# A change to a kernel

A Trainium2 kernel in raw Bass. Each change is traced through the code before it is run; then its result is given, and at the end why.

## The inputs

From the reference program:

~~~python
kernel_name = 'mk_xattn_ffn_d2_seqx_r4_407cd9'
~~~

The reference program's inputs, by name, type and shape:

~~~text
x: float32 [2, 1024, 256]
ctx_1024: float32 [2, 77, 256]
L0_xattn_w_q: float32 [256, 256]
L0_xattn_w_kv: float32 [256, 32]
L0_xattn_w_concat: float32 [256, 256]
L0_ffn_router_w: float32 [8, 256]
L0_ffn_gate_w: float32 [8, 1024, 256]
L0_ffn_up_w: float32 [8, 1024, 256]
L0_ffn_down_w: float32 [8, 256, 1024]
L1_xattn_Wq: float32 [256, 256]
L1_xattn_bq: float32 [256]
L1_xattn_Wk: float32 [256, 256]
L1_xattn_bk: float32 [256]
L1_xattn_Wv: float32 [256, 256]
L1_xattn_bv: float32 [256]
L1_ffn_gate_w: float32 [8, 256]
L1_ffn_w1: float32 [8, 256, 256]
L1_ffn_w2: float32 [8, 256, 256]
L1_ffn_w3: float32 [8, 256, 256]
L1_ffn_w1s: float32 [1, 256, 256]
L1_ffn_w2s: float32 [1, 256, 256]
L1_ffn_w3s: float32 [1, 256, 256]
~~~

## The kernel

This version passes the check below. Parts that the changes do not touch are left out, as marked.

~~~python
import numpy as np
import concourse.bass as bass
from concourse import mybir
from contextlib import ExitStack
P = 128
D = 256
KC = D // P
BATCH, SEQ, NKEY = 2, 1024, 77
NT = BATCH * SEQ // P
GT = 4
NG = NT // GT
GW = GT * P
HEADS, DH = 16, 16
HG = 3
HU = 6
UK = HU * DH
UM = UK + HU
UW = HU * NKEY
KD = 72
NW = -(-UW // P)
# ... lines 21 to 23 left out
FIRST = [sum(BLOCKS_OF[:u]) for u in range(NU + 1)]
# ... lines 25 to 27 left out
SG = FIRST[HG]
POOLED = (2, 5, 6, 7)
KP = NKEY + 1
E = 8
FT = 256
# ... lines 33 to 35 left out
SPAN = (2, 2, 1, 2, 2, 1, 2, 1) * 3
T0 = len(SPAN)
PAIRS, SINGLES = SPAN.count(2), SPAN.count(1)
BLOCKS = 2 * PAIRS + SINGLES
assert BLOCKS == (NT * P * 2 + E * (P - 1)) // P and SINGLES > E
SLOT = [SPAN[:t].count(2) if SPAN[t] == 2 else PAIRS + SPAN[:t].count(1) for t in range(T0)]
COL = [2 * s if s < PAIRS else PAIRS + s for s in SLOT]
COLS = BLOCKS + BLOCKS % 2
# ... lines 44 to 47 left out
TOP = 2
YROWS = TOP * NT * P + ST * FT
F0, F1 = 1024, 256
G0 = F0 // (2 * P)
WB = 1024
NB0 = 6
EPS = 1e-5
class Count:
    def __init__(self, sem):
        self.sem, self.base, self.n, self.start = sem, 0, 0, 0
# ... lines 58 to 64 left out
        self.per, self.base, self.n = per, (i - first) * per + self.start, 0
    def leave(self, trips):
        assert self.n == self.per, (self.n, self.per)
        self.base, self.n = self.start + trips * self.per, 0
def build_program(nc, A):
# ... lines 70 to 73 left out
    with ctx:
        sem = lambda name: ctx.enter_context(nc.semaphore(name))
        xn_d = nc.dram_tensor("xn_d", [TOP * NT * P, D], f32).ap()
        xm_d = nc.dram_tensor("xm_d", [TOP * NT * P, D], f32).ap()
        y0_d = nc.dram_tensor("y0_d", [YROWS, D], f32).ap()
        y1_d = nc.dram_tensor("y1_d", [YROWS, D], f32).ap()
        out_d = A["out"]
# ... lines 81 to 86 stand in the diff
        rank_e = sb("rank_e", [P, NT, E])
        step_b = sb("step_b", [P, 2, E, E])
# ... lines 89 to 110 left out
        x_all = sb("x_all", [P, NT, D])
        lg = sb("lg", [P, NT, E])
        mhalf = sb("mhalf", [P, GT])
        xnb = sb("xnb", [P, NT, D])
# ... lines 115 to 122 left out
            d.update({k: sem(f"n{n}_{k}") for k in ("var", "rstd", "xn", "mm", "hi", "lo")})
# ... lines 124 to 127 left out
        keyed_rows.close()
# ... lines 129 to 137 stand in the diff
        top = sb("top", [P, 2, NT])
# ... lines 139 to 159 left out
        fnd = sb("fnd", [P, COLS])
        eid_f = sb("eid_f", [P, T0])
        eid = [sb(f"eid{n}", [1, T0], i32) for n in range(2)]
# ... lines 163 to 168 left out
        mw_t = sb("mw_t", [P, T0])
# ... lines 170 to 206 left out
        xr = sb("xr", [P, 2, 2, D])
        xe_hi, xe_lo = sb("xe_hi", [P, 2, KC, FT], f32r), sb("xe_lo", [P, 2, KC, FT], f32r)
        sg = sb("sg", [P, 2, 512])
        hf = sb("hf", [P, 2, 512])
        h_hi, h_lo = sb("h_hi", [P, G0, 2, FT], f32r), sb("h_lo", [P, G0, 2, FT], f32r)
        ye = sb("ye", [P, 2, 2, D])
        wr = sb("wr", [P, NB0, WB])
# ... lines 214 to 216 left out
        p1 = sb("p1", [P, 2, GT, KP], f32, t1)
# ... lines 218 to 221 left out
        ws32 = [ws_dg[:, 1, :, :], ws_u[:, :, :], ws_dg[:, 0, :, :]]
        t1.close()
        w_hi, w_lo = sb("w_hi", [P, NB0, WB], f32r), sb("w_lo", [P, NB0, WB], f32r)
        def shared_weights(w):
            return w[:, G0:NB0, :].rearrange("p b n -> p (b n)")[:, 0:3 * KC * D].rearrange("p (w c n) -> p w c n", w=3, c=KC)
        ws_hi, ws_lo = shared_weights(w_hi), shared_weights(w_lo)
        tb_lo = [na["t_hi"], na["t_lo"]]
        def shared_part(h, g):
            at = slice(0, 2) if g == NG - 1 else slice(2, 4)
            return h[:, at, :, :].rearrange("p q j n -> p q (j n)")
# ... lines 232 to 243 stand in the diff
            return wr[:, TOP * (g - 2) + c, :].rearrange("p (t d) -> p t d", d=D)
        ps = ctx.enter_context(nc.psum_tensor("ps", [P, 8, 512], f32))
        x_first, x_in, c_in, w_in0, wc_in, l1_in, ws_in = sem("x_first"), sem("x_in"), sem("c_in"), sem("w_in0"), sem("wc_in"), sem("l1_in"), sem("ws_in")
        ident_ok, const_ok = sem("ident_ok"), sem("const_ok")
# ... lines 248 to 250 left out
        ws0_hi, ws0_lo = sem("ws0_hi"), sem("ws0_lo")
# ... lines 252 to 256 left out
        cc_mm, x1_ok, xn_st, ht_mm = (sem(n) for n in ("cc_mm", "x1_ok", "xn_st", "ht_mm"))
        lg_mm, lg_ok = sem("lg_mm"), sem("lg_ok")
        rw_mm, rw_ok, nm0_ok, raw_mm, t32_ok = sem("rw_mm"), sem("rw_ok"), sem("nm0_ok"), sem("raw_mm"), sem("t32_ok")
        r0 = {k: sem(f"r_{k}") for k in ("sub", "exp", "msk", "mm", "hot", "inv", "eid", "tab", "top")}
        r1 = dict(r0)
        FIRST_ROUTE = dict(sub=2, exp=2, msk=2, mm=1, hot=2, inv=1, eid=1, tab=2, top=0)
        def at(r, k):
            return FIRST_ROUTE[k] if r is r1 else 0
        ws_ok, ws_mm, mw_ok = sem("ws_ok"), sem("ws_mm"), sem("mw_ok")
        lt_mm, lt_cp, st_mm, x2d_ok = sem("lt_mm"), sem("lt_cp"), sem("st_mm"), sem("x2d_ok")
        yl_in, x2_ok, x5_ok = [sem(f"yl_in{b}") for b in range(NG)], sem("x2_ok"), sem("x5_ok")
        l_max, l_exp, p1_mm, p1_ok, o1_mm, x3_ok, t1_ok, x3n_ok = (sem(n) for n in (
            "l_max", "l_exp", "p1_mm", "p1_ok", "o1_mm", "x3_ok", "t1_ok", "x3n_ok"))
        sgu_mm, ss_ok, shf_ok, sh_hi, sh_lo, sd_mm, so_ok, so_st = (sem(n) for n in (
            "sgu_mm", "ss_ok", "shf_ok", "sh_hi", "sh_lo", "sd_mm", "so_ok", "so_st"))
# ... lines 272 to 277 left out
        f0, f1 = ffn_sems(0), ffn_sems(1)
        x1_in, y1_st = [sem(f"x1_in{k}") for k in range(XRING)], [sem(f"y1_st{k}") for k in range(RING)]
        w_in = [sem(f"w_in_{b}") for b in range(NB0)]
        xs_ok = sem("xs_ok")
        wd_hi, wd_lo = sem("wd_hi"), sem("wd_lo")
        nm_ok = sem("nm_ok")
        passed = sem("passed")
        block = ctx.enter_context(nc.Block())
        def mm(out, w, x, start, stop):
            return nc.tensor.matmul(out, w, x, start=start, stop=stop, skip_group_check=True)
        def mm3(out, pairs):
            for n, (wh, wl, xh, xl) in enumerate(pairs):
                mm(out, wh, xh, n == 0, False)
                mm(out, wh, xl, False, False)
                last = mm(out, wl, xh, False, n == len(pairs) - 1)
            return last
        def mm3x(out, pairs):
            for n, (xh, xl, wh, wl) in enumerate(pairs):
                mm(out, xh, wh, n == 0, False)
                mm(out, xh, wl, False, False)
                last = mm(out, xl, wh, False, n == len(pairs) - 1)
            return last
        def chosen(r, k):
# ... lines 301 to 307 stand in the diff
            return 3 * (g % 2)
# ... lines 309 to 319 left out
        def rows(t, g):
            return t[ds(g * GW, GW), :].rearrange("(t p) d -> p t d", p=P)
# ... lines 322 to 324 left out
        def b_tile(a, n=E):
            return a.rearrange("p (t o) -> p t o", o=1).to_broadcast([P, a.shape[1], n])
# ... lines 327 to 379 left out
        def parted(t, b):
            return turns_w.index((t, b)) + 1
        def halves(t, half=None):
            return sum(SPAN[:t]) + (SPAN[t] if half is None else half + 1)
        def parts_of(t, k):
            return sum((2, G0)[SPAN[i] - 1] for i in range(t)) + k + 1
# ... lines 386 to 391 left out
        def moved(t):
            return 16 * sum(SPAN[k] for k in range(t % 2, t + 1, 2))
# ... lines 394 to 396 left out
        def _(sp):
# ... lines 398 to 406 left out
            sp.dma_start(wraw2[:, :, :], A["wc"]).then_inc(wc_in, 16)
            sp.dma_start(rw[:, :, :, :], A["rw"]).then_inc(wc_in, 16)
            for dst, name in ((w1k, "w1k"), (w1qT, "w1qT"), (w1v, "w1v")):
                sp.dma_start(dst[:, :, :], A[name]).then_inc(l1_in, 16)
# ... lines 411 to 416 stand in the diff
                sp.dma_start(rows(xn_d, g + NG), nb["x"][:, :, :]).then_inc(xn_st, 16)
            sp.wait_ge(r0["eid"], 1)
            def load0(t, b, e):
                if t:
                    sp.wait_ge(f0["w_lo"], parted(t - 1, b))
                sp.dma_start(wr[:, b, :], A["w0"][ds(e * (NB0 * P) + b * P, P), :]).then_inc(w_in[b], 16)
            expert = {}
            for t, b in turns_w:
# ... lines 425 to 453 stand in the diff
            for g in range(NG):
                load_y(y1_d, g, landed_late)
            for g in range(NG):
                sp.wait_ge(x5_ok, g + 1)
# ... lines 458 to 461 left out
        def _(pool):
            g = nc.gpsimd
            ch = Count(pool_ch)
            def link(ins):
                ins.then_inc(ch.sem, 1)
                pool.wait_ge(ch.sem, ch.up())
            def root(n, k):
                pool.wait_ge(n["var"], k + 1)
                alone(pool)
                rs = n["rs"][:, k % 2, :]
                link(g.tensor_scalar(rs, n["mv"][:, :, 1], EPS, None, ALU.add))
                g.tensor_tensor(rs, rs, mhalf[:, :], ALU.pow).then_inc(n["rstd"], 1)
# ... lines 474 to 479 stand in the diff
                            pattern=[[-1, HU], [0, NKEY]], channel_multiplier=1).then_inc(const_ok, 1)
            link(g.memset(bd[:, :], 1.0))
            link(g.affine_select(out=bd[:, :], in_=bd[:, :], compare_op=ALU.is_ge, fill=0.0, base=0,
                                 pattern=[[-DH, HU], [0, NKEY]], channel_multiplier=1))
            g.affine_select(out=bd[:, :], in_=bd[:, :], compare_op=ALU.is_ge, fill=0.0, base=DH - 1,
                            pattern=[[DH, HU], [0, NKEY]], channel_multiplier=-1).then_inc(const_ok, 1)
# ... lines 486 to 509 left out
            io = dict(allow_small_or_imprecise_dtypes=True)
# ... lines 511 to 518 left out
            g.iota(tile_b[:, 1, PAIRS:T0, :], pattern=[[-1, SINGLES], [0, E - 1]], base=SINGLES - 1, channel_multiplier=0, **io)
            g.iota(tile_b[:, 0, 0:PAIRS, :], pattern=[[2, PAIRS], [0, E - 1]], base=0, channel_multiplier=0, **io)
# ... lines 521 to 526 stand in the diff
                pool.wait_ge(rc_ok, u + 1)
# ... lines 528 to 580 left out
            for t in range(T0):
                if t + 2 < T0:
# ... lines 583 to 603 stand in the diff
                    ins = g.tensor_scalar(xnb[:, t, :], x_all[:, t, :], mv[:, q, j, 0:1], rs[:, q, j:j + 1], ALU.subtract, ALU.mult)
                ins.then_inc(x3n_ok, 1)
                pool.wait_ge(x3n_ok, 1)
                pool.wait_ge(r1["top"], at(r1, "top") + 2)
                for c in range(TOP):
                    if c:
                        pool.wait_ge(nb["mm"], KC * NG)
                    for j in range(GT):
# ... lines 612 to 623 stand in the diff
            last_rows()
            pool.wait_ge(r1["tab"], at(r1, "tab") + 1)
            pool.wait_ge(xn_st, 64 * NG)
# ... lines 627 to 648 left out
        def _(act):
            s = nc.scalar
            def copy(o, i):
                return s.activation(o, i, ACT.Copy)
# ... lines 653 to 700 left out
            def exponents(r, k):
                act.wait_ge(r["sub"], at(r, "sub") + k + 1)
                ts = chosen(r, k)
                s.activation(ex[:, ts, :], pr[:, ts, :], ACT.Exp).then_inc(r["exp"], 1)
# ... lines 705 to 782 left out
            def y0(t):
                if t >= 2:
                    act.wait_ge(f0["y_st"][t % 2], moved(t - 2))
                if t == 0:
                    act.wait_ge(mw_ok, 1)
                for half in range(SPAN[t]):
                    act.wait_ge(f0["d_mm"], halves(t, half))
                    s.activation(ye[:, t % 2, half, :], ps[:, 4 + half, 0:D], ACT.Copy,
                                 scale=mw_t[:, SLOT[t]:SLOT[t] + 1]).then_inc(f0["y_ok"], 1)
# ... lines 792 to 836 left out
            def turned_h_hi(t, k):
                act.wait_ge(ht_mm, 2 * SPAN[:t].count(1) + k + 1)
                copy(h_hi[:, k, :, :].rearrange("p c n -> p (c n)"), ps[:, (5, 6 + t % 2)[k], :]).then_inc(f0["h_hi"], 1)
            for b in range(NB0):
                w0_hi(0, b)
# ... lines 842 to 853 stand in the diff
                for c in range(KC):
                    act.wait_ge(na["mm"], KC * (NG + g) + c + 1)
                    copy(t1_32[:, g % 2, c, :], ps[:, 3 * (g % 2) + c, :]).then_inc(t1_ok, 1)
            def weigh(g):
                act.wait_ge(l_max, g + 1)
                if g >= 2:
                    act.wait_ge(p1_mm, g - 1)
                    act.wait_ge(x3_ok, GT * (g - 1))
                for j in range(GT):
                    s.activation(p1[:, g % 2, j, 0:NKEY], p1[:, g % 2, j, 0:NKEY], ACT.Exp,
                                 bias=m1[:, g % 2, j:j + 1], accum_out=den1[:, g % 2, j:j + 1]
                                 ).then_inc(l_exp, 1)
            def turned1(g):
                act.wait_ge(p1_mm, g + 1)
                if g >= 2:
                    act.wait_ge(o1_mm, GT * (g - 1))
                copy(pt1[:, g % 2, :, :].rearrange("p c n -> p (c n)"), ps[0:NKEY, 3 * (g % 2) + 2, :]).then_inc(p1_ok, 1)
            def raw_rows(g):
                if g >= 2:
                    act.wait_ge(lt_mm, NG + g - 1)
                for c in range(KC):
                    act.wait_ge(raw_mm, KC * (NG + g) + c + 1)
                    copy(t32[:, g % 2, c, :], ps[:, 6 + c, :]).then_inc(t32_ok, 1)
# ... lines 877 to 884 stand in the diff
                    act.wait_ge(lt_mm, NG + g + 1)
                for c in range(KC):
                    act.wait_ge(nb["mm"], KC * g + c + 1)
                    copy((tb_hi[:, g - 2, c, :] if g >= 2 else tn32[:, g, c, :]), ps[:, banks_turned(g) + c, :]).then_inc(nb["hi"], 1)
            def copy_logits1(g):
                act.wait_ge(lt_mm, NG + g + 1)
                if g >= 1:
                    act.wait_ge(lg_mm, NG + g)
                copy(lgT[:, :], ps[:, 6, 0:P]).then_inc(lt_cp, 1)
# ... lines 894 to 898 left out
            def shared_hi(g):
                for i in range(KC):
                    act.wait_ge(shf_ok, KC * g + i + 1)
                    if g == NG - 1:
                        act.wait_ge(f1["d_mm"], T0)
                    elif g >= 1:
                        act.wait_ge(sd_mm, 2 * g)
# ... lines 906 to 948 stand in the diff
                copy(w_hi[:, 2 * p + b, 0:n], wr[:, 2 * p + b, 0:n]).then_inc((f1["w_hi"], wd_hi)[b], 1)
# ... lines 950 to 1000 left out
        def _(dve):
            v = nc.vector
            ch = Count(dve_ch)
            def link(ins):
                ins.then_inc(ch.sem, 1)
                dve.wait_ge(ch.sem, ch.up())
            def sub(o, a, b):
                return v.tensor_tensor(o, a, b, ALU.subtract)
# ... lines 1009 to 1104 left out
                sub(pr[:, ts, :], lg[:, ts, :], b_tile(mx[:, ts])).then_inc(r["sub"], 1)
            def choose_first(r, k):
                ts = chosen(r, k)
                dve.wait_ge(r["sub"], at(r, "sub") + k + 1)
                link(v.scalar_tensor_tensor(key[:, ts, :], pr[:, ts, :], 0.0, rank_e[:, ts, :], ALU.is_equal, ALU.mult))
                link(v.tensor_reduce(mx[:, ts], key[:, ts, :], AX.X, ALU.max))
                link(v.tensor_tensor(oh[:, 0, ts, :], key[:, ts, :], b_tile(mx[:, ts]), ALU.is_equal))
# ... lines 1112 to 1121 left out
            def scores_of(r, k):
                ts = chosen(r, k)
                link(v.tensor_reduce(top[:, 0, ts], ex[:, ts, :], AX.X, ALU.add))
                link(v.reciprocal(top[:, 0, ts], top[:, 0, ts]))
                v.tensor_tensor(top[:, 1, ts], top[:, 1, ts], top[:, 0, ts], ALU.mult).then_inc(r["top"], 1)
# ... lines 1127 to 1136 left out
                                b_tile(nb["rs"][:, g % 2, :]), ALU.mult).then_inc(lg_ok, 1)
# ... lines 1138 to 1166 left out
            for b in range(SG * (NG + 2)):
# ... lines 1168 to 1226 left out
                if b == 7:
# ... lines 1228 to 1234 stand in the diff
                        v.tensor_scalar(w1qT[:, e, :], w1qT[:, e, :], wq_mean[:, e:e + 1], D ** -0.5, ALU.subtract, ALU.mult)
                        v.tensor_copy(bq_rep[:, e, :], bq[:, e:e + 1].to_broadcast([P, P]))
# ... lines 1237 to 1259 left out
                v.tensor_scalar(eid[n][:, :], eid_f[0:1, :], -float(E - 1), None, ALU.add).then_inc(r["eid"], 1)
# ... lines 1261 to 1315 left out
            v.scalar_tensor_tensor(nm1[:, 0, :], nb["mv"][:, :, 0], -1.0, nb["rs"][:, (NG - 1) % 2, :], ALU.mult, ALU.mult
                                   ).then_inc(nm0_ok, 1)
# ... lines 1318 to 1335 left out
            def pair0(t):
# ... lines 1337 to 1358 left out
                x_lo0(t + 1)
# ... lines 1360 to 1365 stand in the diff
                    dve.wait_ge(f0["silu"], G0 * t + q + 1)
                    v.tensor_tensor(hf[:, q // 2, (q % 2) * FT:(q % 2 + 1) * FT], ps[:, (0, 2, 1, 3)[q], FT:2 * FT],
                                    sg[:, q // 2, (q % 2) * FT:(q % 2 + 1) * FT], ALU.mult).then_inc(f0["h_mul"], 1)
                    if q < 2:
                        w0_lo(t, 4 + q)
                    if q == 2:
                        turned_h_lo(t, 0)
                        if on:
# ... lines 1374 to 1379 stand in the diff
            for b in range(2, NB0):
                w0_lo(0, b)
                if b == NB0 - 2:
                    x_lo0(0)
# ... lines 1384 to 1423 stand in the diff
                dve.wait_ge(st_mm, g + 1)
                dve.wait_ge(na["rstd"], NG + g + 1)
                if g >= 2:
# ... lines 1427 to 1433 stand in the diff
            def residual1(g):
# ... lines 1435 to 1441 left out
            def normed_lo(g):
                for c in range(KC):
                    dve.wait_ge(nb["hi"], KC * g + c + 1)
                    sub(tb_lo[g - 2][:, c, :], ps[:, banks_turned(g) + c, :], tb_hi[:, g - 2, c, :]).then_inc(nb["lo"], 1)
            def keep_logits1(g):
# ... lines 1447 to 1453 stand in the diff
                    if g >= 1:
                        dve.wait_ge(sh_lo, KC * (g - 1) + i + 1)
                    v.tensor_tensor(hfs[:, i, :], ps[:, bank_shared(g, i, 1), :], sgs[:, i, :], ALU.mult).then_inc(shf_ok, 1)
            def shared_lo(g):
                for i in range(KC):
                    dve.wait_ge(sh_hi, KC * g + i + 1)
                    sub(shared_part(h_lo, g)[:, i, :], hfs[:, i, :], shared_part(h_hi, g)[:, i, :]).then_inc(sh_lo, 1)
            def add_shared(g, halves_=range(2)):
                for h in halves_:
# ... lines 1463 to 1513 stand in the diff
                n = SPAN[t] * P
                dve.wait_ge(f1["xt_hi"], t + 1)
                sub(xe_lo[:, t % 2, :, 0:n], ps[:, 6 + t % 2, 0:KC * n].rearrange("p (c n) -> p c n", c=KC),
# ... lines 1517 to 1570 left out
        def _(pe):
# ... lines 1572 to 1585 left out
            def block_rows(b):
                pe.wait_ge(ctx_ok, 1)
                for j in range(NW):
                    at, w = (b * NW + j) * DH, min(P, UW - P * j)
                    for c in range(KC):
                        ins = mm(ps[0:w, 1 + 3 * b, at:at + DH], ctx_rep[:, c, b, P * j:P * j + w], wkv[:, c, DH:2 * DH],
                                 c == 0, c == KC - 1)
# ... lines 1593 to 1599 stand in the diff
                                 c == 0, c == KC - 1)
# ... lines 1601 to 1663 left out
            def idle_products1(k):
                for _ in range(k):
                    mm(ps[:, 5, :], xe_hi[:, 0, 0, 0:P], xe_hi[:, 0, :, :].rearrange("p c n -> p (c n)"), True, True)
            def idle_products2(k, b):
                for _ in range(k):
                    mm(ps[:, b, :], ws_hi[:, 0, 0, 0:P], ws_hi[:, 0:2, 0, :], True, True)
# ... lines 1670 to 1733 left out
            def logits(L, g, bank_):
                if L == 0:
                    bank_free(pe, "l", g + 1)
                pe.wait_ge(t32_ok, KC * (L * NG + g + 1))
                for c in range(KC):
                    for j in range(GT):
                        ins = mm(ps[j * (P // GT):(j + 1) * (P // GT), bank_, 0:P], rwp[:, L, c, :], t32[:, g % 2, c, j * P:(j + 1) * P],
                                 c == 0, c == KC - 1)
                ins.then_inc(lt_mm, 1)
            def logits_turned(L, g, bank_):
                pe.wait_ge(lt_cp, L * NG + g + 1)
                alone(pe)
                T.transpose(ps[:, bank_, 0:P], lgT[:, :], ident[:, :]).then_inc(lg_mm, 1)
# ... lines 1747 to 1920 left out
            mm(ps[:, 7, 0:E], ones[:, :], wsum[:, :], True, True).then_inc(ws_mm, 1)
# ... lines 1922 to 1936 stand in the diff
                        ins = T.transpose(ps[:, b + c, j * P:(j + 1) * P], x_all[:, g * GT + j, c * P:(c + 1) * P], ident[:, :])
                    ins.then_inc(na["mm"], 1)
# ... lines 1939 to 1946 left out
            def turn_weights(g):
                pe.wait_ge(l_exp, GT * (g + 1))
                for j in range(GT):
                    ins = T.transpose(ps[0:NKEY, 3 * (g % 2) + 2, j * P:(j + 1) * P], p1[:, g % 2, j, 0:NKEY], ident[:, :])
                ins.then_inc(p1_mm, 1)
# ... lines 1952 to 1957 left out
            def turn_raw1(g):
# ... lines 1959 to 1964 stand in the diff
                    ins.then_inc(raw_mm, 1)
            def turn_normed1(g):
                if g == NG - 1:
                    pe.wait_ge(x3n_ok, 1)
                else:
                    pe.wait_ge(nb["xn"], NG + g + 1)
                if g >= 2:
                    pe.wait_ge(nb["hi"], KC * (g - 1))
                else:
                    pe.wait_ge(x3_ok, GT * (NG + g - 1))
                for c in range(KC):
                    for j in range(GT):
# ... lines 1977 to 1988 stand in the diff
                            ins = mm(out, ws32[which][:, k, at], tn32[:, g, k, :], k == 0, k == KC - 1)
# ... lines 1990 to 1992 left out
                    if which:
# ... lines 1994 to 1999 stand in the diff
                    pe.wait_ge(so_ok, 2)
                    if h:
                        pe.wait_ge(f1["y_ok"], 1)
                elif g == 2:
                    pe.wait_ge(so_ok, 2 * (g - 1) + 2 - h)
                for j in (2 * h, 2 * h + 1):
                    ins = mm3(ps[:, bank_down(g, h), (j % 2) * D:(j % 2 + 1) * D],
# ... lines 2007 to 2053 stand in the diff
                pe.wait_ge(x1_in[t % XRING], ring_sum(t, XRING))
                n = SPAN[t] * P
# ... lines 2056 to 2081 left out
            def down1(t):
# ... lines 2083 to 2087 left out
                for half in range(SPAN[t]):
                    out, hs = ps[:, 4 + p, half * D:(half + 1) * D], slice(half * P, (half + 1) * P)
                    ins = mm3x(out, [(h_hi[:, p, j, hs], h_lo[:, p, j, hs],
                                      w_hi[:, 2 * p + 1, j * D:(j + 1) * D], w_lo[:, 2 * p + 1, j * D:(j + 1) * D])
                                     for j in range(2)])
# ... lines 2093 to 2099 stand in the diff
            shared_down(0, 1)
            pe.wait_ge(shf_ok, KC * 2)
# ... lines 2102 to 2170 left out
~~~

## The check

Each version is built for the chip and then run in the instruction-level simulator with its race detector on. The run must end, and the outputs must be finite and agree with the reference within bounds. A version can fail by a data race, a semaphore race, a deadlock, NaN or inf, wrong values, a read of memory that it has not written, or a refusal by the build. The simulator fills memory that was never written with NaN and refuses most reads of bytes that still belong to an earlier tile.

## Change 1, to the kernel above

~~~diff
--- before.py
+++ after.py
@@ -81,6 +81,10 @@
         def sb(name, shape, dt=f32, stack=ctx):
             return stack.enter_context(nc.sbuf_tensor(name, shape, dt))
         ident = sb("ident", [P, P])
+        zrow = sb("zrow", [P, D])
+        tok0 = sb("tok0", [P, NT])
+        tok_of = sb("tok_of", [P, NT])
+        tk = sb("tk", [P, 1])
         iota_q = sb("iota_q", [P, P, TL], bf16)
         lane1 = sb("lane1", [P, 1])
         turn_q = sb("turn_q", [P, TOP, NT], bf16)
@@ -129,9 +133,9 @@
         na = norm_set("a", x_a, sb("t_hi_a", [P, KC, GW], f32r), sb("t_lo_a", [P, KC, GW], f32r))
         nb = norm_set("b", xnb[:, 0:GT, :], None, None)
         st1 = {k: sb(f"st1_{k}", [P, 2, GT, 6]) for k in "ab"}
-        mv1 = {k: sb(f"mv1_{k}", [P, 2, GT, 2]) for k in "ab"}
-        rs1 = {k: sb(f"rs1_{k}", [P, 2, GT]) for k in "ab"}
-        nm1 = sb("nm1", [P, 2, GT])
+        mv1 = {k: sb(f"mv1_{k}", [P, NG, GT, 2]) for k in "ab"}
+        rs1 = {k: sb(f"rs1_{k}", [P, NG, GT]) for k in "ab"}
+        nm1 = sb("nm1", [P, NG, GT])
         mx = sb("mx", [P, NT])
         pr = sb("pr", [P, NT, E])
         key = sb("key", [P, NT, E])
@@ -232,12 +236,15 @@
         sgs, hfs = (wr[:, b, :].rearrange("p (c n) -> p c n", c=KC) for b in (4, 5))
         once = [na["x"][:, :, :]] + [b[:, :, :, :].rearrange("p a b n -> p (a b) n") for b in (ye, xr)]
         once += [sg[:, :, :].rearrange("p a (b n) -> p (a b) n", n=D)]
-        def landed(buf, c):
-            return wr[:, 2 + 2 * buf + c, :].rearrange("p (t d) -> p t d", d=D)
         def landed_last(g, c):
-            if g < 2:
-                return landed(g, c)
-            return (h_hi, h_lo)[c][:, 2 * (g - 2):2 * (g - 1), :, :].bitcast(f32).rearrange("p q j n -> p (q j) n")
+            if g < NG - 1:
+                return wr[:, TOP * g + c, :].rearrange("p (t d) -> p t d", d=D)
+            return xr[:, :, :, :].rearrange("p a b d -> p (a b) d") if c else na["x"][:, :, :]
+        last_p = (T0 - 1) % 2
+        at_last = w_lo[:, 0:2, :].rearrange("p b (t q) -> p (b t) q", q=P)
+        y_hi, y_lo = xe_hi[:, last_p, 0, :], xe_lo[:, last_p, 0, :]
+        def bank_last(g):
+            return 3 if g == 1 else 6
         def landed_late(g, c):
             if g < 2:
                 return xnb[:, (TOP * g + c) * GT:(TOP * g + c + 1) * GT, :]
@@ -301,7 +308,7 @@
             cut = NT // 2 if r is r1 else NT - GT
             return (slice(0, cut), slice(cut, NT))[k]
         def bank_shared(g, i, which):
-            return (((0, 1), (2, 5)), ((3, 4), (2, 5)), ((0, 1), (2, 3)), ((0, 1), (2, 3)))[g][i][which]
+            return (((2, 5), (7, 0)), ((3, 4), (2, 5)), ((0, 1), (2, 3)), ((0, 1), (2, 3)))[g][i][which]
         def bank_down(g, h):
             return 5 - h if g == 1 else 6 + h if g == NG - 1 else 4 + h
         def banks_turned(g):
@@ -411,6 +418,9 @@
             sp.dma_start(bk[:, :], A["bk"]).then_inc(l1_in, 16)
             sp.dma_start(bq[:, :], A["bq"]).then_inc(l1_in, 16)
             sp.dma_start(bv[:, :], A["bv"]).then_inc(l1_in, 16)
+            sp.wait_ge(ident_ok, 1)
+            sp.dma_start(y0_d[0:TOP * NT * P, :].rearrange("(a p) d -> p a d", p=P),
+                         zrow[:, :].rearrange("p (o d) -> p o d", o=1).to_broadcast([P, TOP * NT, D])).then_inc(l1_in, 16)
             with sp.Fori(0, NG) as g:
                 sp.wait_ge(nb["xn"], g + 1)
                 sp.dma_start(rows(xn_d, g), nb["x"][:, :, :]).then_inc(xn_st, 16)
@@ -425,29 +435,43 @@
                 if t not in expert:
                     expert[t] = sp.value_load(eid[0][0:1, SLOT[t]:SLOT[t] + 1], min_val=0, max_val=E - 1)
                 load0(t, b, expert[t])
+            def load_y(y_d, g, landing):
+                for c in range(TOP):
+                    sp.dma_start(landing(g, c), rows(y_d, c * NG + g)).then_inc(yl_in[g], 16)
+            for t in (T0 - 2, T0 - 3):
+                sp.wait_ge(f0["y_st"][t % 2], moved(t))
+            sp.wait_ge(f0["w_lo"], parted(T0 - 1, G0 - 1))
+            for g in range(2):
+                load_y(y0_d, g, landed_last)
+            sp.wait_ge(f0["w_lo"], parted(T0 - 1, NB0 - 1))
+            sp.wait_ge(f0["xt_mm"], T0)
+            for g in range(2, NG):
+                load_y(y0_d, g, landed_last)
             sp.wait_ge(f0["gu_mm"], G0 * T0)
             for w in range(3):
                 sp.dma_start(ws32[w], A["ws"][:, w, :, :]).then_inc(ws_in, 16)
-            def load_y(y_d, g, landing):
-                for c in range(TOP):
-                    sp.dma_start(landing(g, c), rows(y_d, c * NG + g)).then_inc(yl_in[g], 16)
-            for p in range(2):
-                sp.wait_ge(f0["y_st"][p], moved(T0 - 2 + p))
-            for g in range(NG):
-                load_y(y0_d, g, landed_last)
-            for g in range(NG):
-                last = g == NG - 1
-                sp.wait_ge(x3n_ok if last else xs_ok, 2 if last else TOP * g + 1)
-                sp.dma_start(rows(xm_d, g), once[g][:, :, :]).then_inc(xn_st, 16)
-                sp.wait_ge(x3n_ok if last else xs_ok, 3 if last else TOP * g + 2)
-                sp.dma_start(rows(xm_d, NG + g), xnb[:, g * GT:(g + 1) * GT, :]).then_inc(xn_st, 16)
-            sp.wait_ge(r1["eid"], at(r1, "eid") + 1)
-            for t in range(T0):
+            def load1(t):
                 e = sp.value_load(eid[1][0:1, SLOT[t]:SLOT[t] + 1], min_val=0, max_val=E - 1)
                 for b, (name, n, lo) in enumerate((("w1gu", WB, f1["w_lo"]), ("w1d", WB // 2, wd_lo))):
                     if t >= 2:
                         sp.wait_ge(lo, t - 1)
                     sp.dma_start(wr[:, 2 * (t % 2) + b, 0:n], A[name][ds(e * P, P), :]).then_inc(w_in[2 * (t % 2) + b], 16)
+            def store_scaled(g, c):
+                last = g == NG - 1
+                sp.wait_ge(x3n_ok if last else xs_ok, 2 + c if last else TOP * g + c + 1)
+                sp.dma_start(rows(xm_d, c * NG + g), xnb[:, g * GT:(g + 1) * GT, :] if c else once[g][:, :, :]).then_inc(xn_st, 16)
+            store_scaled(0, 0)
+            store_scaled(0, 1)
+            store_scaled(1, 0)
+            store_scaled(3, 0)
+            store_scaled(1, 1)
+            store_scaled(2, 0)
+            sp.wait_ge(r1["eid"], at(r1, "eid") + 1)
+            load1(0)
+            store_scaled(3, 1)
+            store_scaled(2, 1)
+            for t in range(1, T0):
+                load1(t)
             sp.wait_ge(wd_lo, T0)
             for t in range(T0 - RING, T0):
                 sp.wait_ge(y1_st[t % RING], ring_sum(t, RING))
@@ -474,6 +498,7 @@
             link(g.memset(ones[:, :], 1.0))
             g.affine_select(out=ident[:, :], in_=ones[:, :], compare_op=ALU.is_equal, fill=0.0, base=0,
                             pattern=[[1, P]], channel_multiplier=-1)
+            g.memset(zrow[:, :], 0.0)
             g.memset(mhalf[:, :], -0.5).then_inc(ident_ok, 1)
             link(g.memset(nege[:, :], -1.0))
             g.affine_select(out=nege[:, :], in_=nege[:, :], compare_op=ALU.is_equal, fill=0.0, base=0,
@@ -521,6 +546,7 @@
             link(g.iota(tile_b[:, 0, PAIRS:T0, :], pattern=[[1, SINGLES], [0, E - 1]], base=2 * PAIRS, channel_multiplier=0, **io))
             g.tensor_scalar(tile_b[:, 0, :, :], tile_b[:, 0, :, :], 0.5, None, ALU.mult)
             g.iota(iota_m[:, :, :], pattern=[[0, T0], [1, E]], base=E - 1, channel_multiplier=0, **io)
+            g.iota(tok0[:, :], pattern=[[P, NT]], base=1, channel_multiplier=0, **io)
             g.iota(pad1[:, :], pattern=[[P, COLS]], base=TOP * NT * P + 1, channel_multiplier=1, **io).then_inc(const_ok, 1)
             def widen(u):
                 h = HEADS_OF[u]
@@ -583,21 +609,29 @@
                     pool.wait_ge(f0["xt_mm"], t + 1)
                     pool.wait_ge(f0["x_in"][t % 2], moved(t))
                     gather(t + 2, xn_d, f0, COL[t + 2], 0, SPAN[t + 2])
+                if t == T0 - 1:
+                    continue
                 pool.wait_ge(f0["y_ok"], halves(t))
                 if t >= 2:
                     pool.wait_ge(f0["y_st"][t % 2], moved(t - 2))
                 scatter(t, y0_d, f0, COL[t], 0, SPAN[t])
+            def sum_experts(g):
+                pool.wait_ge(yl_in[g], 32)
+                link(nc.gpsimd.tensor_tensor(landed_last(g, 0), landed_last(g, 0), landed_last(g, 1), ALU.add))
             def add_experts(g):
-                pool.wait_ge(yl_in[g], 32)
+                pool.wait_ge(x2d_ok, g + 1)
                 x2g = x_all[:, g * GT:(g + 1) * GT, :]
-                link(nc.gpsimd.tensor_tensor(x2g, x2g, landed_last(g, 0), ALU.add))
-                nc.gpsimd.tensor_tensor(x2g, x2g, landed_last(g, 1), ALU.add).then_inc(x2_ok, 1)
+                nc.gpsimd.tensor_tensor(x2g, x2g, landed_last(g, 0), ALU.add).then_inc(x2_ok, 1)
             def root_of(n, k, gr):
-                q = gr % 2
                 pool.wait_ge(n["var"], NG + gr + 1)
-                g.tensor_tensor(rs1[k][:, q, :], rs1[k][:, q, :], mhalf[:, :], ALU.pow).then_inc(n["rstd"], 1)
+                g.tensor_tensor(rs1[k][:, gr, :], rs1[k][:, gr, :], mhalf[:, :], ALU.pow).then_inc(n["rstd"], 1)
+            def shared_parts():
+                pool.wait_ge(ws0_hi, 3)
+                for w in range(3):
+                    ins = g.tensor_tensor(ws_lo[:, w, :, :], ws32[w], ws_hi[:, w, :, :], ALU.subtract)
+                ins.then_inc(ws0_lo, 1)
             def last_rows():
-                q, mv, rs = (NG - 1) % 2, mv1["b"], rs1["b"]
+                q, mv, rs = NG - 1, mv1["b"], rs1["b"]
                 pool.wait_ge(nb["rstd"], 2 * NG)
                 for j in range(GT):
                     t = (NG - 1) * GT + j
@@ -612,12 +646,17 @@
                         t = (NG - 1) * GT + j
                         ins = g.tensor_scalar(xnb[:, t, :] if c else once[NG - 1][:, j, :], xnb[:, t, :], top[:, c, t:t + 1], None, ALU.mult)
                     ins.then_inc(x3n_ok, 1)
+            sum_experts(1)
+            sum_experts(2)
             root_of(na, "a", 0)
+            add_experts(1)
+            sum_experts(3)
+            root_of(na, "a", 1)
             add_experts(2)
-            root_of(na, "a", 1)
             add_experts(3)
             root_of(na, "a", 2)
             root_of(nb, "b", 0)
+            shared_parts()
             root_of(na, "a", 3)
             for gr in range(1, NG):
                 root_of(nb, "b", gr)
@@ -842,12 +881,19 @@
             x_hi0(0)
             for t in range(T0):
                 (single0, pair0)[SPAN[t] - 1](t)
-            y0(T0 - 1)
-            act.wait_ge(ws_in, 48)
-            for w in range(3):
-                ins = copy(ws_hi[:, w, :, :], ws32[w])
-            ins.then_inc(ws0_hi, 1)
+            def last_hi(t):
+                act.wait_ge(f0["y_st"][t % 2], moved(t - 2))
+                act.wait_ge(f0["d_mm"], halves(t, 0))
+                mean = mw_t[:, SLOT[t]:SLOT[t] + 1]
+                s.activation(ye[:, t % 2, 0, :], ps[:, 4, 0:D], ACT.Copy, scale=mean)
+                s.activation(y_hi, ps[:, 4, 0:D], ACT.Copy, scale=mean).then_inc(f0["y_ok"], 1)
+            last_hi(T0 - 1)
             s.activation(warm[:, :], zpad[:, :], ACT.Exp)
+            def shared_weights_hi():
+                act.wait_ge(ws_in, 48)
+                for w in range(3):
+                    ins = copy(ws_hi[:, w, :, :], ws32[w])
+                ins.then_inc(ws0_hi, 1)
             def keyed(g):
                 if g >= 2:
                     act.wait_ge(st_mm, g - 1)
@@ -877,8 +923,8 @@
             def normed_rows(g):
                 act.wait_ge(nm_ok, g + 1)
                 for j in range(GT):
-                    ins = s.activation(xnb[:, g * GT + j, :], x_all[:, g * GT + j, :], ACT.Identity, bias=nm1[:, g % 2, j:j + 1],
-                                       scale=rs1["b"][:, g % 2, j:j + 1])
+                    ins = s.activation(xnb[:, g * GT + j, :], x_all[:, g * GT + j, :], ACT.Identity, bias=nm1[:, g, j:j + 1],
+                                       scale=rs1["b"][:, g, j:j + 1])
                 ins.then_inc(nb["xn"], 1)
             def normed_turned(g):
                 if g >= 2:
@@ -906,43 +952,44 @@
                     copy(shared_part(h_hi, g)[:, i, :], hfs[:, i, :]).then_inc(sh_hi, 1)
             def scaled(g, c):
                 act.wait_ge(r1["top"], at(r1, "top") + g // 2 + 1)
+                if c:
+                    act.wait_ge(nb["mm"], KC * (g + 1))
                 for j in range(GT):
                     t = g * GT + j
                     ins = s.activation(xnb[:, t, :] if c else once[g][:, j, :], xnb[:, t, :], ACT.Copy, scale=top[:, c, t:t + 1])
                 ins.then_inc(xs_ok, 1)
             keyed(0)
+            weigh(0)
             keyed(1)
-            weigh(0)
             turned1(0)
             weigh(1)
             turned1(1)
             keyed(2)
             raw_rows(0)
+            shared_weights_hi()
+            copy_logits1(0)
             keyed(3)
-            copy_logits1(0)
             weigh(2)
+            turned1(2)
+            raw_rows(1)
+            weigh(3)
+            copy_logits1(1)
+            turned1(3)
+            raw_rows(2)
             normed_rows(0)
-            turned1(2)
-            weigh(3)
-            raw_rows(1)
-            turned1(3)
-            copy_logits1(1)
-            normed_rows(1)
-            raw_rows(2)
             copy_logits1(2)
             exponents(r1, 0)
+            normed_rows(1)
+            raw_rows(3)
+            normed_turned(0)
+            copy_logits1(3)
+            normed_turned(1)
+            exponents(r1, 1)
             normed_rows(2)
-            raw_rows(3)
-            copy_logits1(3)
-            normed_turned(0)
-            exponents(r1, 1)
-            normed_turned(1)
+            for k in range(TOP * (NG - 1)):
+                scaled(k // TOP, k % TOP)
             normed_turned(2)
-            for k in range(TOP * 2):
-                scaled(k // TOP, k % TOP)
             normed_turned(3)
-            for k in range(TOP * 2, TOP * (NG - 1)):
-                scaled(k // TOP, k % TOP)
             def w1_hi(t, b):
                 p, n = t % 2, (WB, WB // 2)[b]
                 act.wait_ge(w_in[2 * p + b], 16 * (T0 + t // 2 + 1))
@@ -1228,7 +1275,7 @@
                     dve.wait_ge(ws0_hi, 2)
                     sub(wc_lo[:, :, :], wraw2[:, :, :], wc_hi[:, :, :]).then_inc(ws0_lo, 1)
                 if b == NBLK + 4:
-                    dve.wait_ge(l1_in, 96)
+                    dve.wait_ge(l1_in, 112)
                     link(v.tensor_reduce(wq_mean[:, :], w1qT, AX.X, ALU.add))
                     link(v.tensor_scalar(wq_mean[:, :], wq_mean[:, :], 1.0 / D, None, ALU.mult))
                     for e in range(KC):
@@ -1360,6 +1407,16 @@
                 if SPAN[t + 1] == 2:
                     w0_lo(t + 1, 4)
                     w0_lo(t + 1, 5)
+            def places_last(part):
+                ts = (slice(0, NT - GT), slice(NT - GT, NT))[part]
+                n = ts.stop - ts.start
+                if not part:
+                    col = fnd[:, COL[T0 - 1]:COL[T0 - 1] + 1]
+                    link(v.tensor_scalar(tk[:, :], col, float(NT * P), -float(NT * P), ALU.is_gt, ALU.mult))
+                    link(v.tensor_tensor(tk[:, :], tk[:, :], col, ALU.add))
+                    link(v.tensor_scalar(tok_of[:, :], tok0[:, :], tk[:, 0:1], -1.0, ALU.subtract, ALU.mult))
+                v.tensor_tensor(at_last[:, ts, :], iota_q[:, :, 0:1].rearrange("p q t -> p t q").to_broadcast([P, n, P]),
+                                b_tile(tok_of[:, ts], P), ALU.is_equal)
             def single0(t):
                 on = t + 1 < T0
                 for q in range(G0):
@@ -1374,6 +1431,8 @@
                             w0_lo(t + 1, 0)
                 if on:
                     x_lo0(t + 1)
+                else:
+                    places_last(0)
                 turned_h_lo(t, 1)
                 if on:
                     w0_lo(t + 1, 1)
@@ -1384,40 +1443,40 @@
             mean_weights()
             for t in range(T0):
                 (single0, pair0)[SPAN[t] - 1](t)
-            dve.wait_ge(ws0_hi, 3)
-            for w in range(3):
-                ins = sub(ws_lo[:, w, :, :], ws32[w], ws_hi[:, w, :, :])
-            ins.then_inc(ws0_lo, 1)
-            def add_rows(g, c):
+            def add_rows(g):
                 dve.wait_ge(yl_in[g], 32)
                 x2g = x_all[:, g * GT:(g + 1) * GT, :]
-                ins = v.tensor_tensor(x2g, x2g, landed_last(g, c), ALU.add)
-                if c:
-                    ins.then_inc(x2d_ok, 1)
-                    dve.wait_ge(x2d_ok, g + 1)
-                else:
-                    link(ins)
+                for c in range(TOP):
+                    link(v.tensor_tensor(x2g, x2g, landed_last(g, c), ALU.add))
+            def last_lo(t):
+                dve.wait_ge(f0["y_ok"], halves(t, 0))
+                sub(y_lo, ye[:, t % 2, 0, :], y_hi).then_inc(f0["h_lo"], 1)
+            def add_last_tile(g):
+                dve.wait_ge(f0["d_mm"], BLOCKS + g + 1)
+                for h in range(2):
+                    x2t = x_all[:, g * GT + 2 * h:g * GT + 2 * h + 2, :]
+                    ins = v.tensor_tensor(x2t, ps[:, bank_last(g) + h, :].rearrange("p (t d) -> p t d", t=2), x2t, ALU.add)
+                ins.then_inc(x2d_ok, 1)
             def statistics1(n, k, g):
                 q = g % 2
-                if k == "a" and g >= 2:
-                    dve.wait_ge(x2_ok, g - 1)
+                if k == "a":
+                    if g:
+                        dve.wait_ge(x2_ok, g)
+                    else:
+                        dve.wait_ge(x2d_ok, 1)
                 if k == "b":
                     dve.wait_ge(x3_ok, GT * (g + 1))
                 alone(dve)
-                if g >= 2:
-                    dve.wait_ge(n["rstd"], NG + g - 1)
-                    if k == "b":
-                        dve.wait_ge(n["xn"], NG + g - 1)
                 for j in range(GT):
                     ins = v.bn_stats(st1[k][:, q, j, :], x_all[:, g * GT + j, :])
                 link(ins)
                 for j in range(GT):
-                    ins = v.bn_aggr(mv1[k][:, q, j, :], st1[k][:, q, j, :])
+                    ins = v.bn_aggr(mv1[k][:, g, j, :], st1[k][:, q, j, :])
                 link(ins)
-                v.tensor_scalar(rs1[k][:, q, :], mv1[k][:, q, :, 1], EPS, None, ALU.add).then_inc(n["var"], 1)
+                v.tensor_scalar(rs1[k][:, g, :], mv1[k][:, g, :, 1], EPS, None, ALU.add).then_inc(n["var"], 1)
             def shift_of(g):
                 dve.wait_ge(nb["rstd"], NG + g + 1)
-                v.scalar_tensor_tensor(nm1[:, g % 2, :], mv1["b"][:, g % 2, :, 0], -1.0, rs1["b"][:, g % 2, :], ALU.mult, ALU.mult
+                v.scalar_tensor_tensor(nm1[:, g, :], mv1["b"][:, g, :, 0], -1.0, rs1["b"][:, g, :], ALU.mult, ALU.mult
                                        ).then_inc(nm_ok, 1)
             def top_of1(g):
                 q = g % 2
@@ -1427,7 +1486,7 @@
                     dve.wait_ge(p1_mm, g - 1)
                     dve.wait_ge(l_exp, GT * (g - 1))
                 for j in range(GT):
-                    ins = v.scalar_tensor_tensor(p1[:, q, j, 0:NKEY], ps[:, 3 * q + 2, j * KP:j * KP + NKEY], rs1["a"][:, q, j:j + 1],
+                    ins = v.scalar_tensor_tensor(p1[:, q, j, 0:NKEY], ps[:, 3 * q + 2, j * KP:j * KP + NKEY], rs1["a"][:, g, j:j + 1],
                                                  c0_b[:, batch_of(g), :], ALU.mult, ALU.add)
                 link(ins)
                 v.tensor_reduce(m1[:, q, :], p1[:, q, :, 0:NKEY], AX.X, ALU.max, negate=True).then_inc(l_max, 1)
@@ -1447,7 +1506,7 @@
                 dve.wait_ge(lg_mm, NG + g + 1)
                 dve.wait_ge(nb["rstd"], NG + g + 1)
                 v.tensor_tensor(group(lg, g), ps[:, 7, 0:P].rearrange("p (t e) -> p t e", t=GT)[:, :, 0:E],
-                                b_tile(rs1["b"][:, g % 2, :]), ALU.mult).then_inc(lg_ok, 1)
+                                b_tile(rs1["b"][:, g, :]), ALU.mult).then_inc(lg_ok, 1)
             def gated(g, parts=range(KC)):
                 for i in parts:
                     dve.wait_ge(ss_ok, KC * g + i + 1)
@@ -1463,51 +1522,55 @@
                     dve.wait_ge(sd_mm, 2 * g + h + 1)
                     x2t = x_all[:, g * GT + 2 * h:g * GT + 2 * h + 2, :]
                     v.tensor_tensor(x2t, ps[:, bank_down(g, h), :].rearrange("p (t d) -> p t d", t=2), x2t, ALU.add).then_inc(so_ok, 1)
-            add_rows(0, 0)
-            add_rows(0, 1)
+            add_rows(0)
+            places_last(1)
+            last_lo(T0 - 1)
+            add_last_tile(0)
             statistics1(na, "a", 0)
-            add_rows(1, 0)
-            add_rows(1, 1)
+            add_last_tile(1)
             top_of1(0)
+            add_last_tile(2)
             statistics1(na, "a", 1)
-            statistics1(na, "a", 2)
+            add_last_tile(3)
             top_of1(1)
             residual1(0)
+            statistics1(na, "a", 2)
             statistics1(nb, "b", 0)
             residual1(1)
-            shift_of(0)
             top_of1(2)
             statistics1(na, "a", 3)
+            shift_of(0)
+            keep_logits1(0)
             statistics1(nb, "b", 1)
-            keep_logits1(0)
             top_of1(3)
-            shift_of(1)
             residual1(2)
             keep_logits1(1)
             dve.wait_ge(lg_ok, NG + 2)
             exceed(r1, 0)
             statistics1(nb, "b", 2)
+            shift_of(1)
             residual1(3)
+            choose_first(r1, 0)
+            keep_logits1(2)
             shift_of(2)
-            choose_first(r1, 0)
             statistics1(nb, "b", 3)
-            keep_logits1(2)
             choose_second(r1, 0)
-            scores_of(r1, 0)
             keep_logits1(3)
             dve.wait_ge(lg_ok, 2 * NG)
             exceed(r1, 1)
+            scores_of(r1, 0)
             choose(r1, 1)
-            normed_lo(2)
             place(1, r1)
-            normed_lo(3)
             def w1_lo(t, b):
                 p, n = t % 2, (WB, WB // 2)[b]
                 dve.wait_ge((f1["w_hi"], wd_hi)[b], t + 1)
                 sub(w_lo[:, 2 * p + b, 0:n], wr[:, 2 * p + b, 0:n], w_hi[:, 2 * p + b, 0:n]
                     ).then_inc((f1["w_lo"], wd_lo)[b], 1)
             tables(1, r1)
-            gated(0)
+            gated(0, (0,))
+            normed_lo(2)
+            normed_lo(3)
+            gated(0, (1,))
             w1_lo(0, 0)
             w1_lo(0, 1)
             def x1_lo(t):
@@ -1593,7 +1656,7 @@
                 ins.then_inc(kv_mm, 1)
             pe.wait_ge(ident_ok, 1)
             def layer1_rows():
-                pe.wait_ge(l1_in, 96)
+                pe.wait_ge(l1_in, 112)
                 for e in range(KC):
                     for c in range(KC):
                         ins = mm(ps[:, 0, e * D:e * D + BATCH * NKEY], w1k[:, c, e * P:(e + 1) * P], ctxT[:, c, :],
@@ -1922,15 +1985,25 @@
             for t in range(T0):
                 (single0, pair0)[SPAN[t] - 1](t)
             down_single(T0 - 1, 1)
-            pe.wait_ge(ws0_lo, 3)
             pe.wait_ge(vg_hi, 1 + KC)
             pe.wait_ge(c0_ok, 1)
+            def last_tile(g):
+                if g == 0:
+                    pe.wait_ge(f0["h_lo"], parts_of(T0 - 1, 1) + 1)
+                if g >= 2:
+                    pe.wait_ge(x2d_ok, 2 * g - 3)
+                for j in range(GT):
+                    out = ps[:, bank_last(g) + j // 2, (j % 2) * D:(j % 2 + 1) * D]
+                    mm(out, at_last[:, g * GT + j, :], y_hi, True, False)
+                    ins = mm(out, at_last[:, g * GT + j, :], y_lo, False, True)
+                ins.then_inc(f0["d_mm"], 1)
             def turn_summed(g):
                 b = 3 * (g % 2)
-                if g < 2:
-                    pe.wait_ge(x2d_ok, g + 1)
+                if g == 0:
+                    pe.wait_ge(x2d_ok, 1)
                 else:
-                    pe.wait_ge(x2_ok, g - 1)
+                    pe.wait_ge(x2_ok, g)
+                if g >= 2:
                     pe.wait_ge(x3_ok, GT * (g - 1))
                 for c in range(KC):
                     for j in range(GT):
@@ -1959,6 +2032,8 @@
                 pe.wait_ge(x3_ok, GT * (g + 1))
                 if g:
                     pe.wait_ge(lg_ok, NG + g)
+                else:
+                    pe.wait_ge(x2d_ok, NG)
                 for c in range(KC):
                     for j in range(GT):
                         ins = T.transpose(ps[:, 6 + c, j * P:(j + 1) * P], x_all[:, g * GT + j, c * P:(c + 1) * P], ident[:, :])
@@ -1977,12 +2052,18 @@
                         ins = T.transpose(ps[:, banks_turned(g) + c, j * P:(j + 1) * P], xnb[:, g * GT + j, c * P:(c + 1) * P], ident[:, :])
                     ins.then_inc(nb["mm"], 1)
             def shared(g, i, parts=range(2)):
-                if i == 0 and g < 2:
-                    pe.wait_ge(nb["lo"], KC * (g + 1))
+                if g == 0 and i == 0:
+                    pe.wait_ge(nb["hi"], KC * 2)
+                elif g == 1 and i == 0:
+                    pe.wait_ge(nb["lo"], KC * 2)
+                elif g == 1:
+                    pe.wait_ge(shf_ok, 1)
                 elif g:
                     pe.wait_ge(shf_ok, KC * (g - 1) + i + 1)
                 at = slice(i * P, (i + 1) * P)
                 for which in parts:
+                    if g == 0 and i and which:
+                        pe.wait_ge(nb["lo"], KC)
                     out = ps[:, bank_shared(g, i, which), :]
                     if g < 2:
                         for k in range(KC):
@@ -1994,6 +2075,7 @@
                         ins.then_inc(sgu_mm, 1)
             def shared_down(g, h):
                 pe.wait_ge(sh_lo, KC * (g + 1))
+                pe.wait_ge(ws0_lo, 3)
                 if g == 0:
                     pe.wait_ge(shf_ok, KC + 1 + h)
                 elif g == 1:
@@ -2007,47 +2089,50 @@
                               [(shared_part(h_hi, g)[:, c, j * P:(j + 1) * P], shared_part(h_lo, g)[:, c, j * P:(j + 1) * P],
                                 ws_hi[:, 2, c, :], ws_lo[:, 2, c, :]) for c in range(KC)])
                 ins.then_inc(sd_mm, 1)
-            pe.wait_ge(f0["y_ok"], halves(T0 - 1, 0))
-            idle_products1(30)
+            idle_products1(6)
+            last_tile(0)
+            last_tile(1)
             turn_summed(0)
-            idle_products1(9)
+            last_tile(2)
             scores1(0)
             turn_summed(1)
+            last_tile(3)
+            turn_weights(0)
             scores1(1)
-            turn_weights(0)
             values1(0)
             turn_weights(1)
+            turn_raw1(0)
+            turn_summed(2)
             values1(1)
-            turn_summed(2)
-            turn_raw1(0)
             scores1(2)
+            logits(1, 0, 6)
             turn_summed(3)
-            logits(1, 0, 6)
+            logits_turned(1, 0, 7)
             scores1(3)
-            logits_turned(1, 0, 7)
             turn_weights(2)
+            turn_raw1(1)
             values1(2)
-            turn_raw1(1)
+            logits(1, 1, 6)
+            logits_turned(1, 1, 7)
             turn_weights(3)
-            logits(1, 1, 6)
+            turn_raw1(2)
             values1(3)
-            logits_turned(1, 1, 7)
-            turn_raw1(2)
-            turn_normed1(0)
             logits(1, 2, 6)
             logits_turned(1, 2, 7)
+            turn_normed1(0)
             turn_raw1(3)
+            turn_normed1(1)
             logits(1, 3, 6)
             logits_turned(1, 3, 7)
-            turn_normed1(1)
             count(r1, 6, 0)
+            count(r1, 6, 1)
             turn_normed1(2)
             turn_normed1(3)
-            count(r1, 6, 1)
+            pe.wait_ge(r1["eid"], at(r1, "eid") + 1)
             shared(0, 0)
-            shared(0, 1)
-            idle_products2(10, 7)
+            shared(0, 1, range(1))
             invert(r1, 1, 6)
+            shared(0, 1, range(1, 2))
             shared(1, 0)
             shared(1, 1)
             def transpose1(t):
@@ -2093,7 +2178,6 @@
                 ins.then_inc(f1["d_mm"], 1)
             pe.wait_ge(r1["tab"], at(r1, "tab") + 2)
             transpose1(0)
-            idle_products2(6, 7)
             pe.wait_ge(shf_ok, KC)
             gate_up1(0, 1)
             shared_down(0, 0)
~~~

### Trace

1. Hunks in diff order.
   - New SBUF `zrow`, `tok0`, `tok_of`, `tk`; `mv1`, `rs1`, `nm1` go from 2 slots to NG=4.
   - `landed_last` moves to wr[0..5] (g=0..2) and x_a/xr (g=3); `at_last` is w_lo blocks 0:2; `y_hi`, `y_lo` are xe_hi/xe_lo slot 1; `bank_last` is 3,4 or 6,7; `bank_shared(0)` becomes (2,5),(7,0).
   - SP: y0_d is zeroed (l1_in 96 to 112), y loads come earlier, xm_d stores are reordered around `load1(0)`.
   - Pool: memset `zrow`, iota `tok0`, no scatter for T0-1, `sum_experts`, `add_experts`, `shared_parts`.
   - ACT: `last_hi`, `shared_weights_hi`, `scaled` wait, new order.
   - DVE: `places_last`, `last_lo`, `add_last_tile`, ring waits dropped, new order.
   - PE: `last_tile`, new waits in `shared`, `shared_down`, `turn_raw1`, new order.

2. Does the last tile leave unwritten y0_d rows? Its scatter is skipped by `continue`, and its rows are still loaded by `load_y`. The zero DMA covers rows 0..4095 (32 x 128), after `sp.wait_ge(ident_ok, 1)`. Pool writes `zrow` before the memset carrying that increment, in the way `ident` is already signalled. Six DMAs on l1_in made 96, the seventh makes 112; both printed waiters are raised. Scatters follow through PE and DVE work gated by l1_in. The rows read as zero.

3. Are the store counts right? T0=24; SPAN sums to 39=BLOCKS. T0-1=23 is a single of parity 1. SP waits y_st[0] at moved(22) and y_st[1] at moved(21), exactly the last scatters on each parity. `last_hi` also waits moved(21) before writing ye slot 1.

4. Is the placement arithmetic right? COL[23]=15+23=38, inside COLS=40. `tok0`=1+128t. `tk` takes 2048 off when the entry exceeds 2048; `pad1` starts at 4097, so entries look 1-based. `tok_of` is tk-1-128t, the row inside token tile t. With K the row of the expert tile and M the token, `at_last` as stationary and `y_hi` as moving give the token's row; a padding entry matches nothing. The values of `iota_q` and `fnd` come from omitted lines. All three small operations are linked before their readers.

5. Could `at_last` overwrite weights still in use? `places_last(0)` follows the q loop, whose q=3 step waits silu 4t+4; that needs all gate-up products, the readers of w_lo[0:4]. The down weights are blocks 4,5. The next printed writer, `w1_lo(0,0)`, follows `add_last_tile(3)` on DVE, so PE has read it. However, `p1` comes from stack t1, closed before w_hi and w_lo are allocated, so some t1 tensors may share their bytes. The sizes are in omitted lines, so an overlap with w_lo[0:2] is not shown.

6. Last-tile values: `last_hi` waits d_mm 39, writes ye then y_hi, y_ok=39. `last_lo` waits 39, subtracts, raises h_lo by one; `parts_of(T0-1, 1) + 1` is exactly that. xe slot 1 was last read by gate-up products already finished. `idle_products1(6)` reads xe_hi slot 0 and writes bank 5, whose readers preceded the last down product. `last_tile(g)` makes d_mm 40+g, matching `BLOCKS + g + 1`.

7. Bank reuse: tile 0 uses 6,7; tile 1 uses 3,4, after y_ok released bank 4. Tile 2 waits x2d_ok 1, tile 3 waits 3, so 6,7 were read. `turn_summed(1)` writes 3,4 after x2_ok 1, and Pool raises that only after x2d_ok 2. `turn_raw1(0)` waits x2d_ok 4 for 6,7. These pairs are ordered.

8. Landing buffers. wr[0..3] wait `parted(T0-1, G0-1)`; blocks 4,5 of a single are handled inside its q loop, after 0..3. wr[4,5] wait block 5; xr waits xt_mm 24. `scaled(0,0)` later writes x_a and `scaled(2,0)` writes xr; both wait for top, raised after `keep_logits1(3)`, hence after x2_ok 3 and `sum_experts(3)`. `load1(0)` and `load1(1)` follow eid, later again.

9. Deadlock, first trips: DVE `add_last_tile(0)`, `statistics1` a0 (x2d_ok 1), `add_last_tile(1)`, `top_of1(0)`; PE gives scores1(0) after ACT `keyed(0)`, and Pool's root a0 waits only for its sums and var. `statistics1` a1 needs x2_ok 1, available after x2d_ok 2. PE `turn_weights(0)` needs `weigh(0)`, now ahead of `keyed(1)`; `scores1(1)` follows.
   - Middle: Pool `shared_parts` blocks root a3 until ws0_hi 3. ACT reaches it after `keyed(2)` and `raw_rows(0)`, needing `turn_summed(2)` and `turn_raw1(0)`. `top_of1(3)` comes later, so no cycle.
   - Last: `turn_normed1(1)` before `logits(1, 3, 6)` needs `normed_rows(1)`, which ACT issues before `raw_rows(3)`. `scaled(2, 1)` needs nb mm 6, from `turn_normed1(2)` behind both counts; those need `choose(r1, 1)`, fed by `exponents(r1, 1)` earlier on ACT. SP's stores need xs_ok 1..6 and x3n_ok 2,3, all produced without `load1(0)`. No cycle on printed lines.

10. Dropped waits: `statistics1` lost its ring waits, but mv1, rs1 and nm1 now have one slot per group; every printed layer-1 reader uses g. st1 keeps two slots and DVE alone uses it, with links.

11. Shared expert: PE no longer waits ws0_lo before products. ws_hi[0:3] is copied after d_mm, so w_hi[4:6] is free. `shared(0, 0)` reads ws32; its nb hi 4 comes from ACT after ACT waited ws_in 48. `shared_down` waits ws0_lo 3 before ws_lo, and `shared(2)` follows it. Banks: 0 waits nb lo 2, the end of `normed_lo(2)`; 7 follows `keep_logits1(3)` through the counts; 2,5 for g=1 wait shf_ok 1, which covers the silu read through ss_ok. PE runs `invert` before its nb lo wait, and DVE runs `tables` before `normed_lo`, so that order is consistent.

12. In-place scaling: `scaled(g, 1)` overwrites xnb only after nb mm 2(g+1), so the moved transposes have read it. SBUF growth is about 1.3 KiB; the total cannot be formed.

13. Weighing: no printed line gives a certain fault. The riskiest access is `at_last` over w_lo[0:2]; its gate-up readers are closed by the silu wait at q=3, while a t1 overlap stays unseen. The forecast is a pass, with a data race the main alternative.

Verdict before the run: it passes the check (chance of passing: 70 in 100).

### Result

The version failed with a data race.

~~~text
RaceCondition: Single-core race (core 0)
READ(xnb) without proper synchronization with prior op WRITE(xnb) which is Activation instruction #614, but this READ is only synchronized with Activation instructions through #613.
Prior Instruction I-4455 : ACT Activation wait:S[nm_ok]>=3 out=[dt.float32@xnb_set+2048:[[4096, 128], [1, 256]]] in=[dt.float32@x_all_set+2048:[[4096, 128], [1, 256]], dt.float32@nm1_set+8:[[16, 128], [1, 1]], dt.float32@rs1_b_set+8:[[16, 128], [1, 1]], 0] func=ActivationFunctionType.Identity 
Current Instruction I-4482 : ACT Activation wait:S[r_top]>=2 out=[dt.float32@xr_set:[[1024, 128], [1, 256]]] in=[dt.float32@xnb_set+2048:[[4096, 128], [1, 256]], 0, dt.float32@top_set+8:[[32, 128], [1, 1]], 0] func=ActivationFunctionType.Copy 
~~~

## Trying a fix

The message says that ACT's read of `xnb` at element 2048, tile 8, the first of group 2, is synchronized only through Activation #613, while #614 wrote that tile. #614 is `normed_rows(2)` (nm_ok 3); the reader is `scaled(2, 0)`, writing `xr` after r_top 2. The new order puts `normed_rows(2)` after `exponents(r1, 1)` and moves `scaled(2, 0)` ahead of `normed_turned(2)`, whose nb mm wait had closed this read through PE. The added mm wait serves only c=1; before group 2 it reaches 4, so covers groups 0 and 1. r_top 2 rests on the earlier exponents. A repair must await `normed_rows(g)`: nb xn NG + g + 1, in the c=0 branch. Moving `normed_turned(2)` back would undo the new order. Groups 0 and 1 already have `normed_turned`; `last_rows` waits x3n_ok 1.

~~~diff
--- before.py
+++ after.py
@@ -955,4 +955,6 @@
                 if c:
                     act.wait_ge(nb["mm"], KC * (g + 1))
+                else:
+                    act.wait_ge(nb["xn"], NG + g + 1)
                 for j in range(GT):
                     t = g * GT + j
~~~

Each `normed_rows(g)` raises nb xn on its last activation, so NG + 3 covers all four tiles of group 2 before `scaled(2, 0)` reads them. The increments precede the wait on ACT itself, so no deadlock arises, and no count or buffer changes. The remaining risk is a second race further on, among the reordered stores, shared-expert banks or `w1_lo`, which the stop hid. The printed chains for those look closed, so a pass is more likely. Chance of passing: 80 in 100.

The patched version passed the check.

The run confirms that the `nb["xn"]` wait cures the race: it supplies the write's completion, and the order holds in the program. Simulator only; the patched version was not run on a chip. For groups 0 and 1 the wait is redundant; `scaled(2, 0)` gives up starting before the last write of `normed_rows(2)` completes. One wait before the `scaled` loop would also do. "r_top 2 rests on the earlier exponents" agrees with the message: #613, just before #614 in the new ACT order, is `exponents(r1, 1)`. The wait that ties it to r_top lies in left-out lines.

## Why change 1 failed

In the check, ACT's program order alone does not order a read after a write: the reader needs a wait that carries the write's completion to it, or an explicit drain between the two. The message shows this rule, since both of its instructions are ACT's. In the kernel before the change, `normed_rows(2)` preceded `exponents(r1, 1)`, and `normed_turned(2)` came before `scaled(2, 0)`; either place could carry the order.

For a chip (not run) the matter is open. The Trainium skill's Vector engine page measured stale same-engine reads, a ScalarE accumulator used by the next op included, but one intervening DVE op cured the DVE cases. Here 19 ACT operations intervene, unlike those consecutive pairs.

The trace in hindsight. Step 12 is where the check fell short: "`scaled(g, 1)` overwrites xnb only after nb mm 2(g+1)". It tested the c=1 branch as a write and never asked who orders the c=0 branch's read of the same rows. Step 8 followed the destinations `x_a` and `xr` of the c=0 operations, not their source. Step 9 walked the new ACT order for cycles only, so ACT's own program order was silently taken as enough.

The printed order showed it: `exponents(r1, 1)`, `normed_rows(2)`, the `scaled` loop, then `normed_turned(2)`. Group 0 is written before `exponents(r1, 0)`, and group 1 is covered by `normed_turned(1)`; group 2 has neither.

Step 13's riskiest access, `at_last` over `w_lo`, was not the fault; the patched version keeps it unchanged. Its forecast of a pass was false, and "no printed line gives a certain fault" passed over the ACT order and the single wait of `scaled(2, 0)`, which are both printed; only the wait on the exponents, behind r_top, is not.

To carry over. When instructions of one engine are reordered, take each read of a buffer that the same engine wrote and follow the semaphore waits at or before it back to the last instruction they prove complete. A producer moved behind that point, or a reader moved ahead of the wait that covered it, loses its cover, even with the queue order unchanged between the pair.
